# A change to a kernel

A Trainium2 kernel in Tile for eight cores. Each change is traced through the code before it is run; then its result is given, and at the end why.

## The inputs

From the reference program:

~~~python
kernel_name = 'mk_sandwich_d2_jaxref_r8_e1bb50'
~~~

The reference program's inputs, by name, type and shape, before any split over the cores:

~~~text
L0_attn_data: bfloat16 [2, 1024, 128]
L0_attn_W_qkv: bfloat16 [128, 3072]
L0_attn_b_qkv: bfloat16 [3072]
L0_attn_W_out: bfloat16 [1024, 128]
L0_attn_b_out: bfloat16 [128]
L0_ffn_enc_W: bfloat16 [128, 256]
L0_ffn_enc_b: bfloat16 [256]
L0_ffn_s2c_W: bfloat16 [256, 64]
L0_ffn_s2c_b: bfloat16 [64]
L0_ffn_rW1: bfloat16 [64, 64]
L0_ffn_rb1: bfloat16 [64]
L0_ffn_rW2: bfloat16 [64, 8]
L0_ffn_rb2: bfloat16 [8]
L0_ffn_We1: bfloat16 [8, 64, 128]
L0_ffn_be1: bfloat16 [8, 128]
L0_ffn_We2: bfloat16 [8, 128, 64]
L0_ffn_be2: bfloat16 [8, 64]
L0_ffn_c2s_W: bfloat16 [64, 256]
L0_ffn_c2s_b: bfloat16 [256]
L0_ffn_dec_W: bfloat16 [256, 128]
L0_ffn_dec_b: bfloat16 [128]
L0_ffn_ln_g: bfloat16 [128]
L0_ffn_ln_b: bfloat16 [128]
L1_attn_w_qkv: bfloat16 [384, 128]
L1_attn_b_qkv: bfloat16 [384]
L1_attn_w_o: bfloat16 [128, 128]
L1_attn_b_o: bfloat16 [128]
L1_ffn_Wr: bfloat16 [128, 8]
L1_ffn_W1: bfloat16 [8, 128, 512]
L1_ffn_b1: bfloat16 [8, 512]
L1_ffn_W2: bfloat16 [8, 512, 128]
L1_ffn_b2: bfloat16 [8, 128]
~~~

## The kernel

This version passes the check below.

~~~python
import numpy as np
import ml_dtypes
import concourse.bass as bass
import concourse.tile as tile
from concourse import mybir
F32 = mybir.dt.float32
BF = mybir.dt.bfloat16
HF = mybir.dt.float16
I32 = mybir.dt.int32
U32 = mybir.dt.uint32
AF = mybir.ActivationFunctionType
ALU = mybir.AluOpType
AX = mybir.AxisListType
PSUM = bass.MemoryType.PSUM
def input_shard_spec():
    return {"L0_attn_data": ("core_a", None, None)}
SAFE = 60.0
def kernel(tc, ins, outs):
    nc = tc.nc
    out = outs[0]
    x = ins["L0_attn_data"]
    eye = np.eye(128, dtype=np.float32)
    hm = (np.arange(128)[:, None] % 8 == np.arange(128)[None, :] % 8).astype(np.float32)
    c_ident = nc.inline_tensor(eye.astype(np.float16), name="own_ident")
    blk = (np.arange(128)[:, None] // 32 == np.arange(4)[None, :]).astype(np.float32)
    c_misc = nc.inline_tensor(np.concatenate([eye, hm, blk], axis=1).astype(ml_dtypes.bfloat16), name="own_misc")
    with (
        tc.tile_pool(name="wp", bufs=1) as wp,
        tc.tile_pool(name="wk", bufs=2) as wk,
        tc.tile_pool(name="sm", bufs=4) as sm,
    ):
        def row1(ap):
            return ap.rearrange("(a n) -> a n", a=1)
        xk = wp.tile([128, 8, 128], BF, name="xk")
        xs = x[0].rearrange("(p b) d -> p b d", p=128)
        for hh, eng in ((0, nc.sync), (1, nc.scalar)):
            eng.dma_start(out=xk[:, hh * 4:hh * 4 + 4, :], in_=xs[:, hh * 4:hh * 4 + 4, :])
        pid = nc.partition_id()
        grp = pid // 4
        qi = pid % 4
        wqkv = wp.tile([128, 3, 256], BF, name="wqkv")
        nc.sync.dma_start(
            out=wqkv[:],
            in_=ins["L0_attn_W_qkv"][:, :].rearrange("d (s c) -> d s c", s=3)[:, :, bass.ds(qi * 256, 256)],
        )
        ident = wp.tile([128, 128], HF, name="ident")
        nc.sync.dma_start(out=ident[:], in_=c_ident[:, :])
        bq = ins["L0_attn_b_qkv"]
        bcolb = wp.tile([128, 2], BF, name="bcolb")
        nc.sync.dma_start(out=bcolb[:], in_=bq[0:1024].rearrange("(n w) -> w n", w=128)[:, bass.ds(qi * 2, 2)])
        bvb = wp.tile([128, 4, 64], BF, name="bvb")
        nc.sync.dma_start(
            out=bvb[:].rearrange("p h d -> p (h d)"), in_=row1(bq[2048:3072])[:, bass.ds(qi * 256, 256)].to_broadcast([128, 256]),
        )
        dum = wp.tile([1, 4], F32, name="dum")
        ones = wp.tile([1, 256], BF, name="ones")
        nc.gpsimd.memset(ones[:], 1.0)
        wrm = wp.tile([128, 512], HF, name="wrm")
        nc.gpsimd.memset(wrm[:], 0.0)
        vA = wp.tile([128, 8, 4, 65], HF, name="vA")
        nc.gpsimd.memset(vA[:, :, :, 64:65], 1.0)
        nc.scalar.activation(dum[0:1, 0:1], ones[0:1, 0:1], AF.Exp)
        mhalf = wp.tile([128, 4], F32, name="mhalf")
        nc.gpsimd.memset(mhalf[:], -0.5)
        wout = wp.tile([128, 2, 128], BF, name="wout")
        wo_all = ins["L0_attn_W_out"][:, :].rearrange("(j p) d -> p j d", p=128)
        nc.sync.dma_start(out=wout[:], in_=wo_all[:, bass.ds(qi * 2, 2), :])
        misc = wp.tile([128, 260], BF, name="misc")
        nc.sync.dma_start(out=misc[:], in_=c_misc[:, :])
        identb = misc[:, 0:128]
        hmask = misc[:, 128:256]
        blk32 = misc[:, 256:260]
        xo = wp.tile([128, 2, 128], BF, name="xo")
        nc.sync.dma_start(
            out=xo[:],
            in_=x[0].rearrange("(p q b) d -> p q b d", p=128, q=4)[:, bass.ds(qi, 1), :, :],
        )
        rows = wp.tile([1, 2048], BF, name="rows")
        ro = {}
        o = 0
        def addrow(key, ap, n):
            nonlocal o
            ro[key] = (o, n)
            nc.sync.dma_start(out=rows[0:1, o:o + n], in_=ap)
            o += n
        def R(key, i=0, w=None):
            a, n = ro[key]
            w = n if w is None else w
            return rows[0:1, a + i * w:a + i * w + w]
        addrow("b_out", row1(ins["L0_attn_b_out"][:]), 128)
        addrow("enc_b", row1(ins["L0_ffn_enc_b"][:]), 256)
        addrow("s2c_b", row1(ins["L0_ffn_s2c_b"][:]), 64)
        addrow("be2", ins["L0_ffn_be2"][:, :].rearrange("(a e) m -> a (e m)", a=1), 512)
        addrow("c2s_b", row1(ins["L0_ffn_c2s_b"][:]), 256)
        addrow("dec_b", row1(ins["L0_ffn_dec_b"][:]), 128)
        addrow("b1qkv", row1(ins["L1_attn_b_qkv"][:]), 384)
        addrow("b_o", row1(ins["L1_attn_b_o"][:]), 128)
        b2 = wp.tile([128, 128], BF, name="b2")
        g32 = wp.tile([128, 2, 32], HF, name="g32")
        encw = wp.tile([128, 256], BF, name="encw")
        s2cw = wp.tile([128, 2, 64], BF, name="s2cw")
        rw1 = wp.tile([128, 64], BF, name="rw1")
        rw2 = wp.tile([65, 8], BF, name="rw2")
        we1 = wp.tile([128, 8, 128], BF, name="we1")
        we2 = wp.tile([128, 8, 64], BF, name="we2")
        c2sw = wp.tile([128, 256], BF, name="c2sw")
        decw = wp.tile([128, 2, 128], BF, name="decw")
        lng = wp.tile([128, 2, 128], BF, name="lng")
        wqkv1 = wp.tile([128, 3, 128], BF, name="wqkv1")
        wo1 = wp.tile([128, 128], BF, name="wo1")
        wr = wp.tile([128, 8], BF, name="wr")
        w1 = wp.tile([128, 8, 512], HF, name="w1")
        w1a = wp.tile([128, 8, 512], BF, name="w1a")
        w1b = wp.tile([128, 8, 512], BF, name="w1b")
        w2 = wp.tile([128, 8, 4, 128], BF, name="w2")
        send = wp.tile([128, 8, 258], HF, name="send")
        recv = wp.tile([128, 8, 258], HF, name="recv")
        wall = wp.tile([128, 3072], BF, name="wall")
        woall = wp.tile([64, 16, 128], BF, name="woall")
        ball = wp.tile([1, 3072], BF, name="ball")
        def late_loads():
            q = nc.sync
            for t in (rw1, we1):
                nc.gpsimd.memset(t[64:128], 0.0)
            q.dma_start(out=wall[:], in_=ins["L0_attn_W_qkv"][:, :])
            q.dma_start(out=woall[:], in_=ins["L0_attn_W_out"][:, :].rearrange("(h p) d -> p h d", p=64))
            q.dma_start(out=ball[:], in_=row1(bq[:]))
            q.dma_start(out=encw[:], in_=ins["L0_ffn_enc_W"][:, :])
            q.dma_start(out=s2cw[:], in_=ins["L0_ffn_s2c_W"][:, :].rearrange("(j p) d -> p j d", p=128))
            q.dma_start(out=rw1[0:64, :], in_=ins["L0_ffn_rW1"][:, :])
            q.dma_start(out=rw1[64:65, :], in_=row1(ins["L0_ffn_rb1"][:]))
            q.dma_start(out=rw2[0:64, :], in_=ins["L0_ffn_rW2"][:, :])
            q.dma_start(out=rw2[64:65, :], in_=row1(ins["L0_ffn_rb2"][:]))
            q.dma_start(out=we1[0:64, :, :], in_=ins["L0_ffn_We1"][:, :, :].rearrange("e m h -> m e h"))
            q.dma_start(out=we1[64:65, :, :].rearrange("a e h -> a (e h)"), in_=ins["L0_ffn_be1"][:, :].rearrange("(a e) h -> a (e h)", a=1))
            q.dma_start(out=we2[:], in_=ins["L0_ffn_We2"][:, :, :].rearrange("e h m -> h e m"))
            for a in range(2):
                q.dma_start(out=c2sw[a * 64:(a + 1) * 64, :], in_=ins["L0_ffn_c2s_W"][:, :])
            q.dma_start(out=decw[:], in_=ins["L0_ffn_dec_W"][:, :].rearrange("(j p) d -> p j d", p=128))
            for i, k in enumerate(("L0_ffn_ln_g", "L0_ffn_ln_b")):
                q.dma_start(out=lng[:, i, :], in_=row1(ins[k][:]).to_broadcast([128, 128]))
            q.dma_start(out=wqkv1[:], in_=ins["L1_attn_w_qkv"][:, :].rearrange("(j p) d -> p j d", p=128))
            q.dma_start(out=wo1[:], in_=ins["L1_attn_w_o"][:, :])
            q.dma_start(out=wr[:], in_=ins["L1_ffn_Wr"][:, :])
            W1 = ins["L1_ffn_W1"]
            q.dma_start(out=w1a[1:128, :, :], in_=W1[:, 1:128, :].rearrange("e d h -> d e h"))
            q.dma_start(out=w1a[0:1, :, :].rearrange("a e h -> a (e h)"), in_=ins["L1_ffn_b1"][:, :].rearrange("(a e) h -> a (e h)", a=1))
            nc.gpsimd.memset(ct[64:128, :], 0.0)
            nc.gpsimd.memset(ct[64:65, :], 1.0)
            nc.gpsimd.memset(rt[64:65, :], 1.0)
            nc.gpsimd.memset(g32[:], 0.0)
            nc.gpsimd.memset(b2[:], 0.0)
            for k in range(4):
                q.dma_start(out=b2[k * 32:k * 32 + 8, :], in_=ins["L1_ffn_b2"][:, :])
            nc.gpsimd.memset(w1b[0:1, :, :], 0.0)
            q.dma_start(out=w1b[1:128, :, :], in_=W1[:, 0:1, :].rearrange("e a h -> a e h").to_broadcast([127, 8, 512]))
            for e in range(8):
                nc.gpsimd.tensor_tensor(w1[:, e, :], w1a[:, e, :], w1b[:, e, :], ALU.subtract)
            q.dma_start(out=w2[:], in_=ins["L1_ffn_W2"][:, :, :].rearrange("e (n p) d -> p e n d", p=128))
        ct = wp.tile([128, 256], HF, name="ct")
        rt = wp.tile([65, 256], HF, name="rt")
        iota = wp.tile([128, 8], U32, name="iota")
        nc.gpsimd.iota(iota[:], [[1, 8]], base=0, channel_multiplier=0)
        def moments(src, n, tag):
            st = sm.tile([128, n, 6], F32, name="st_" + tag)
            mv = sm.tile([128, n, 2], F32, name="mv_" + tag)
            for b in range(n):
                nc.vector.bn_stats(st[:, b, :], src(b))
            for b in range(n):
                nc.vector.bn_aggr(mv[:, b, :], st[:, b, :])
            return mv
        def rsqrt(var, n, tag):
            rs = sm.tile([128, n], F32, name="rs_" + tag)
            v = sm.tile([128, n], F32, name="v_" + tag)
            nc.vector.tensor_scalar(v[:], var, 1e-5, None, ALU.add)
            nc.gpsimd.tensor_tensor(rs[:], v[:], mhalf[:, 0:n], ALU.pow)
            return rs
        def stats(src, n, tag):
            mv = moments(src, n, tag)
            return mv, rsqrt(mv[:, :, 1], n, tag)
        def norm(dst, src, mv, rs, b):
            nc.vector.tensor_scalar(dst, src, mv[:, b, 0:1], rs[:, b:b + 1], ALU.subtract, ALU.mult)
        ET = mybir.EngineType
        order = tc.manual_schedule(engines={ET.PE, ET.Activation, ET.DVE, ET.Pool})
        order.__enter__()
        pool_y = tc.tile_pool(name="psY", bufs=1, space=PSUM)
        psY = pool_y.__enter__()
        with (
            tc.tile_pool(name="psS", bufs=2, space=PSUM) as psS,
            tc.tile_pool(name="psO", bufs=1, space=PSUM) as psO,
            tc.tile_pool(name="psP", bufs=2, space=PSUM) as psP,
            tc.tile_pool(name="pp", bufs=3) as pp,
        ):
            def keep_warm(n):
                t = psP.tile([128, 512], F32, name="warm0", tag="p")
                for i in range(n):
                    nc.tensor.matmul(t[:], wrm[:, 0:128], wrm[:])
            xnT = wp.tile([128, 1024], HF, name="xnT")
            keep_warm(9)
            st01 = [stats(lambda b: xk[:, g * 4 + b, :], 4, "a%d" % g) for g in range(2)]
            bcol = wp.tile([128, 2], F32, name="bcol")
            nc.gpsimd.tensor_copy(bcol[:], bcolb[:])
            nc.gpsimd.memset(send[:], 0.0)
            qT = wp.tile([128, 4, 2, 256], HF, name="qT")
            kT = wp.tile([128, 2, 1024], HF, name="kT")
            def proj_k(j, g, eng):
                k_ps = psP.tile([128, 512], F32, name="k_ps", tag="p")
                nc.tensor.matmul(k_ps[:], wqkv[:, 1, j * 128:(j + 1) * 128], xnT[:, g * 512:(g + 1) * 512])
                if eng == 0:
                    nc.scalar.copy(kT[:, j, g * 512:(g + 1) * 512], k_ps[:])
                else:
                    nc.vector.tensor_copy(kT[:, j, g * 512:(g + 1) * 512], k_ps[:])
            xns, tps = [], []
            for g in range(2):
                mv, rs = st01[g]
                xn = wp.tile([128, 4, 128], HF, name="xn%d" % g)
                nmr = sm.tile([128, 1], F32, name="nmr%d" % g)
                nc.vector.scalar_tensor_tensor(nmr[:], mv[:, 3, 0:1], -1.0, rs[:, 3:4], ALU.mult, ALU.mult)
                for b in range(3):
                    norm(xn[:, b, :], xk[:, g * 4 + b, :], mv, rs, b)
                nc.scalar.activation(xn[:, 3, :], xk[:, g * 4 + 3, :], AF.Identity, bias=nmr[:], scale=rs[:, 3:4])
                tp = psP.tile([128, 512], HF, name="tp", tag="p")
                for b in (0, 1, 3, 2):
                    if g == 1 and b == 3:
                        proj_k(0, 0, 0)
                    nc.tensor.transpose(tp[:, b * 128:(b + 1) * 128], xn[:, b, :], ident[:])
                if g == 0:
                    keep_warm(4)
                    nc.scalar.copy(xnT[:, 0:512], tp[:])
                else:
                    nc.vector.tensor_copy(xnT[:, 512:1024], tp[:])
            def chunk(c):
                return (qi + (1 + c)) % 4 if c < 3 else qi
            def proj_q(c, j):
                q_ps = psP.tile([128, 256], F32, name="q_ps", tag="p")
                nc.tensor.matmul(q_ps[:], wqkv[:, 0, j * 128:(j + 1) * 128], xnT[:, bass.ds(chunk(c) * 256, 256)])
                nc.vector.tensor_scalar(qT[:, c, j, :], q_ps[:], bcol[:, j:j + 1], None, ALU.add)
            def proj_v(k2):
                ps, tag = ((psY, "yps"), (psO, "ops"), (psP, "p"), (psP, "p"))[k2]
                v_ps = ps.tile([128, 2, 4, 64], F32, name="v_ps", tag=tag)
                for k in range(2):
                    kb = k2 * 2 + k
                    nc.tensor.matmul(v_ps[:, k, :, :], xnT[:, kb * 128:(kb + 1) * 128], wqkv[:, 2, :])
                nc.vector.tensor_tensor(
                    vA[:, k2 * 2:k2 * 2 + 2, :, 0:64], v_ps[:], bvb[:].unsqueeze(1).to_broadcast([128, 2, 4, 64]), ALU.add,
                )
            S, P, O, Y, ON, OT = {}, {}, {}, {}, {}, {}
            def emit_S(g, dummies=0):
                u, cc = divmod(g, 4)
                c, j = divmod(u, 2)
                t = S[g] = psS.tile([128, 2, 2, 256], F32, name="S")
                for i in range(dummies):
                    nc.tensor.matmul(t[:, 0, :, :].rearrange("p k q -> p (k q)"), wrm[:, 0:128], wrm[:])
                for k in range(2):
                    kb = cc * 2 + k
                    for h in range(2):
                        nc.tensor.matmul(
                            t[:, h, k, :],
                            kT[h * 64:(h + 1) * 64, j, kb * 128:(kb + 1) * 128],
                            qT[h * 64:(h + 1) * 64, c, j, :],
                        )
            def emit_exp(g):
                u, cc = divmod(g, 4)
                if cc == 0:
                    P[u] = pp.tile([128, 2, 8, 256], BF, name="P")
                nc.scalar.activation(P[u][:, :, cc * 2:cc * 2 + 2, :], S.pop(g)[:], AF.Exp, scale=0.125)
            def emit_AV(g):
                u, cc = divmod(g, 4)
                c, j = divmod(u, 2)
                if cc == 0:
                    O[u] = psO.tile([128, 4, 65], F32, name="ops", tag="ops")
                for k in range(2):
                    kb = cc * 2 + k
                    for h in range(2):
                        for qb in range(2):
                            nc.tensor.matmul(
                                O[u][:, qb * 2 + h, :],
                                P[u][:, h, kb, qb * 128:(qb + 1) * 128],
                                vA[:, kb, j * 2 + h, :],
                                start=(kb == 0 and h == 0 and qb == 0), stop=(kb == 7), skip_group_check=True,
                            )
            def post1(u):
                ops = O.pop(u)
                ri = sm.tile([128, 4], F32, name="ri")
                nc.vector.reciprocal(ri[:], ops[:, :, 64])
                on = ON[u] = wk.tile([128, 4, 64], HF, name="on")
                nc.vector.tensor_tensor(on[:], ops[:, :, 0:64], ri[:].unsqueeze(2).to_broadcast([128, 4, 64]), ALU.mult)
            def post2(u, ps=None, tag="p"):
                on = ON.pop(u)
                tp = (ps or psP).tile([128, 256], HF, name="otp", tag=tag)
                for qb in range(2):
                    nc.tensor.transpose(tp[:, qb * 128:(qb + 1) * 128], on[:, qb * 2:qb * 2 + 2, :].rearrange("p a b -> p (a b)"), ident[:])
                oT = OT[u] = wk.tile([128, 256], HF, name="oT")
                nc.vector.tensor_copy(oT[:], tp[:])
            def post3(u):
                c, j = divmod(u, 2)
                oT = OT.pop(u)
                if j == 0:
                    Y[c] = psY.tile([128, 2, 128], F32, name="yps", tag="yps")
                for qb in range(2):
                    nc.tensor.matmul(
                        Y[c][:, qb, :], oT[:, qb * 128:(qb + 1) * 128], wout[:, j, :],
                        start=(j == 0 and qb == 0), stop=(j == 1), skip_group_check=True,
                    )
                if j == 1 and c < 3:
                    nc.vector.tensor_copy(
                        send[:, bass.ds(grp * 4 + chunk(c), 1), 0:256].rearrange("p a f -> p (a f)"),
                        Y[c][:].rearrange("p a b -> p (a b)"),
                    )
            mq = wp.tile([128, 4, 2], F32, name="mq")
            mm = wp.tile([128, 4], F32, name="mm")
            def bound_q(c):
                nc.vector.tensor_reduce(mq[:, c, :], qT[:, c, :, :], axis=AX.X, op=ALU.max, apply_absolute_value=True)
            mk = wp.tile([128, 2, 2], F32, name="mk")
            def bound_k(j, i):
                nc.vector.tensor_reduce(
                    mk[:, i, j:j + 1], kT[:, j, i * 512:(i + 1) * 512], axis=AX.X, op=ALU.max, apply_absolute_value=True,
                )
            hsel = wp.tile([128, 2], F32, name="hsel")
            nc.gpsimd.memset(hsel[:], 0.0)
            nc.gpsimd.memset(hsel[0:64, 0:1], 1.0)
            nc.gpsimd.memset(hsel[64:128, 1:2], 1.0)
            onec = wp.tile([128, 1], F32, name="onec")
            nc.gpsimd.memset(onec[:], 1.0)
            msq = wp.tile([128, 2, 4], F32, name="msq")
            def bound1():
                nc.vector.tensor_reduce(mm[:, 0:2], mq[:].rearrange("p c j -> p j c"), axis=AX.X, op=ALU.max)
                nc.vector.tensor_tensor(mm[:, 2:4], mk[:, 0, :], mk[:, 1, :], ALU.max)
                for i in range(2):
                    nc.vector.scalar_tensor_tensor(msq[:, i, :], mm[:], hsel[:, i:i + 1], mm[:], ALU.mult, ALU.mult)
            def bound2():
                nrm = psP.tile([1, 2, 4], F32, name="nrm", tag="p")
                nc.tensor.matmul(nrm[:].rearrange("a i c -> a (i c)"), onec[:], msq[:].rearrange("p i c -> p (i c)"))
                qn = sm.tile([1, 2, 2], F32, name="qn")
                nc.vector.tensor_copy(qn[:], nrm[:, :, 0:2])
                prod = sm.tile([1, 2, 2], F32, name="prod")
                nc.vector.tensor_tensor(prod[:], qn[:], nrm[:, :, 2:4], ALU.mult)
                ok = sm.tile([1, 4], F32, name="okf")
                nc.vector.tensor_scalar(ok[:], prod[:].rearrange("a i c -> a (i c)"), (8.0 * SAFE) ** 2, None, ALU.is_le)
                allok = sm.tile([1, 1], F32, name="allok")
                nc.vector.tensor_reduce(allok[:], ok[:], axis=AX.X, op=ALU.min)
                nc.vector.tensor_scalar(
                    send[0:1, :, 256:257].rearrange("a s f -> a (s f)"), allok[:].to_broadcast([1, 8]), -1.0, 1.0, ALU.mult, ALU.add,
                )
            def add_recv():
                yf = Y[3][:].rearrange("p a b -> p (a b)")
                for b in range(2):
                    nc.tensor.matmul(Y[3][:, b, :], ones[0:1, 0:128], R("b_out"), start=False, stop=False, skip_group_check=True)
                for s in range(4):
                    nc.tensor.matmul(
                        yf, ident[:], recv[:, bass.ds(grp * 4 + s, 1), 0:256].rearrange("p a f -> p (a f)"),
                        start=False, stop=False, skip_group_check=True,
                    )
            def exchange():
                with tc.collective(replica_groups=[list(range(8))], shared_outs=[recv[:]], sems=1) as cc:
                    (rsem,) = cc.sems
                    cc.remote_dma_broadcast_einops(recv[:], send[:], remote_sem=rsem, rearrange="R p S f -> S p R f")
                    cc.wait_inc(rsem, 16, acquire=[recv[:]])
            w1T = wp.tile([128, 3, 128], BF, name="w1T")
            woT = wp.tile([128, 128], BF, name="woT")
            wop = wp.tile([128, 128], BF, name="wop")
            def prep_l1():
                tw = psP.tile([128, 3, 128], BF, name="tw", tag="p")
                for s in range(3):
                    nc.tensor.transpose(tw[:, s, :], wqkv1[:, s, :], identb)
                nc.scalar.copy(w1T[:], tw[:])
                nc.gpsimd.tensor_copy(wop[:].rearrange("d (j h) -> d h j", h=8), wo1[:].rearrange("d (h j) -> d h j", h=8))
                two = psP.tile([128, 128], BF, name="two", tag="p")
                nc.tensor.transpose(two[:], wop[:], identb)
                nc.scalar.copy(woT[:], two[:])
            nmx = wp.tile([128, 2], F32, name="nmx")
            vxe = wp.tile([128, 2], F32, name="vxe")
            xo64 = wp.tile([128, 2, 128], F32, name="xo64")
            def stats_xo():
                mvx = moments(lambda b: xo[:, b, :], 2, "xo")
                nc.vector.tensor_scalar(nmx[:], mvx[:, :, 0], -1.0, None, ALU.mult)
                nc.vector.tensor_scalar(vxe[:], mvx[:, :, 1], 1e-5, None, ALU.add)
                nc.vector.tensor_scalar(xo64[:], xo[:], 1.0 / 64, None, ALU.mult)
            fill = {g: [] for g in range(40)}
            proj_q(0, 0)
            proj_k(0, 1, 0)
            proj_v(0)
            proj_v(1)
            emit_S(0)
            emit_S(1)
            proj_q(0, 1)
            proj_k(1, 0, 1)
            fill[0] += [lambda: proj_v(2), late_loads]
            fill[1] += [lambda: proj_v(3)]
            fill[2] += [lambda: proj_k(1, 1, 1)]
            av = {30: 31}
            for a in range(30):
                av[a] = a // 2 * 2 + 2
            for u in range(7):
                fill[4 * u + 4] += [lambda u=u: post1(u)]
                fill[4 * u + 6] += [lambda u=u: post2(u)]
                fill[4 * u + 8 if u < 6 else 31] += [lambda u=u: post3(u)]
            for c, j, st in ((1, 0, 5), (1, 1, 7), (2, 0, 11), (2, 1, 15), (3, 0, 19), (3, 1, 21)):
                fill[st] += [lambda c=c, j=j: proj_q(c, j)]
            for st, j, i in ((11, 0, 0), (13, 0, 1), (14, 1, 0), (15, 1, 1)):
                fill[st] += [lambda j=j, i=i: bound_k(j, i)]
            for st, c in ((17, 0), (19, 1), (21, 2), (23, 3)):
                fill[st] += [lambda c=c: bound_q(c)]
            fill[25] += [bound1]
            fill[26] += [bound2]
            fill[27] += [stats_xo]
            fill[28] += [exchange]
            for g in range(32):
                emit_exp(g)
                first = g < 4
                if first:
                    emit_S(g + 2)
                for f in fill[g] if g < 2 else []:
                    f()
                for a in range(31):
                    if av[a] == g:
                        emit_AV(a)
                for f in fill[g] if g >= 2 else []:
                    f()
                if not first and g < 30:
                    emit_S(g + 2)
            emit_AV(31)
            flag = wp.tile([1, 1], I32, name="flag")
            nc.vector.tensor_reduce(flag[:], recv[0:1, :, 256], axis=AX.X, op=ALU.max)
            post1(7)
            prep_l1()
            add_recv()
            yps = Y[3]
        unsafe = nc.values_load(
            flag[0:1, 0:1], min_val=0, max_val=1, skip_runtime_bounds_check_because="the flag is a maximum over zeros and ones",
        )
        with tc.If(unsafe != 0):
            with (
                tc.tile_pool(name="fbS", bufs=1, space=PSUM) as fbS,
                tc.tile_pool(name="fbP", bufs=2, space=PSUM) as fbP,
                tc.tile_pool(name="fbO", bufs=1, space=PSUM) as fbO,
                tc.tile_pool(name="fbs", bufs=2) as fbs,
                tc.tile_pool(name="fb1", bufs=1) as fb1,
            ):
                nc.vector.memset(ON[7][:], 0.0)
                for b in range(2):
                    nc.tensor.matmul(yps[:, b, :], ones[0:1, 0:128], R("b_out"), start=(b == 0), stop=False, skip_group_check=True)
                with tc.For_i(0, 16) as h:
                    qh = fb1.tile([64, 256], F32, name="qh")
                    kh = fb1.tile([64, 1024], F32, name="kh")
                    vh = fb1.tile([128, 8, 64], BF, name="vh")
                    t = fbP.tile([64, 256], F32, name="fq", tag="f")
                    nc.tensor.matmul(t[:], ball[0:1, bass.ds(h * 64, 64)], ones[0:1, :], start=True, stop=False)
                    nc.tensor.matmul(t[:], wall[:, bass.ds(h * 64, 64)], xnT[:, bass.ds(qi * 256, 256)], start=False, stop=True)
                    nc.vector.tensor_copy(qh[:], t[:])
                    for g in range(2):
                        t = fbP.tile([64, 512], F32, name="fk", tag="f")
                        nc.tensor.matmul(t[:], wall[:, bass.ds(h * 64 + 1024, 64)], xnT[:, g * 512:(g + 1) * 512])
                        nc.vector.tensor_copy(kh[:, g * 512:(g + 1) * 512], t[:])
                    t = fbP.tile([128, 8, 64], F32, name="fv", tag="f")
                    for kb in range(8):
                        nc.tensor.matmul(t[:, kb, :], ones[0:1, 0:128], ball[0:1, bass.ds(h * 64 + 2048, 64)], start=True, stop=False)
                        nc.tensor.matmul(t[:, kb, :], xnT[:, kb * 128:(kb + 1) * 128], wall[:, bass.ds(h * 64 + 2048, 64)], start=False, stop=True)
                    nc.vector.tensor_copy(vh[:], t[:])
                    for b in range(2):
                        sc = fbS.tile([128, 1024], F32, name="fsc")
                        for g in range(2):
                            nc.tensor.matmul(sc[:, g * 512:(g + 1) * 512], qh[:, b * 128:(b + 1) * 128], kh[:, g * 512:(g + 1) * 512])
                        mx = fbs.tile([128, 1], F32, name="fmx")
                        nc.vector.tensor_reduce(mx[:], sc[:], axis=AX.X, op=ALU.max)
                        nm = fbs.tile([128, 1], F32, name="fnm")
                        nc.vector.tensor_scalar(nm[:], mx[:], -0.125, None, ALU.mult)
                        pr = fbs.tile([128, 1024], HF, name="fpr")
                        ssum = fbs.tile([128, 1], F32, name="fsum")
                        nc.scalar.activation(pr[:], sc[:], AF.Exp, bias=nm[:], scale=0.125, accum_out=ssum[:])
                        ri = fbs.tile([128, 1], F32, name="fri")
                        nc.vector.reciprocal(ri[:], ssum[:])
                        pt = fbs.tile([128, 8, 128], HF, name="fpt")
                        for g in range(2):
                            t = fbP.tile([128, 4, 128], HF, name="ftp", tag="f")
                            for kb in range(4):
                                nc.tensor.transpose(t[:, kb, :], pr[:, (g * 4 + kb) * 128:(g * 4 + kb + 1) * 128], ident[:])
                            nc.vector.tensor_copy(pt[:, g * 4:g * 4 + 4, :], t[:])
                        o = fbO.tile([128, 64], F32, name="fo")
                        for kb in range(8):
                            nc.tensor.matmul(o[:], pt[:, kb, :], vh[:, kb, :], start=(kb == 0), stop=(kb == 7))
                        on = fbs.tile([128, 64], HF, name="fon")
                        nc.vector.tensor_scalar(on[:], o[:], ri[:], None, ALU.mult)
                        t = fbP.tile([64, 128], HF, name="fot", tag="f")
                        nc.tensor.transpose(t[:], on[:], ident[:])
                        ot = fbs.tile([64, 128], HF, name="fotS")
                        nc.vector.tensor_copy(ot[:], t[:])
                        nc.tensor.matmul(
                            yps[:, b, :], ot[:], woall[:, bass.ds(h, 1), :].rearrange("p a d -> p (a d)"),
                            start=False, stop=False, skip_group_check=True,
                        )
        if True:
            nc.scalar.activation(dum[0:1, 1:2], ones[0:1, 0:1], AF.Sigmoid)
            n4 = wp.tile([128, 2, 128], HF, name="n4")
            nc.gpsimd.memset(n4[:, :, 0:1], 1.0)
            def warm(t, n, src=None):
                src = wrm if src is None else src
                for i in range(n):
                    nc.tensor.matmul(t, src[:, 0:t.shape[0]], src[:, 0:t.shape[1]])
            def mid(y, base, tag, n=None, during=None):
                X, nm, ve, X64 = base
                mv = moments(lambda b: y[:, b, :], 2, tag)
                def col(name):
                    return sm.tile([128, 2], F32, name=name + "_" + tag)
                v, rs, rv, nmu, cov, vv, ve2, rs2, nm2 = [col(k) for k in ("v", "rs", "rv", "nmu", "cov", "vv", "ve", "rs2", "nm2")]
                nc.vector.tensor_scalar(v[:], mv[:, :, 1], 1e-5, None, ALU.add)
                nc.gpsimd.tensor_tensor(rs[:], v[:], mhalf[:, 0:2], ALU.pow)
                nc.vector.tensor_scalar(nmu[:], mv[:, :, 0], -1.0, None, ALU.mult)
                nc.vector.reciprocal(rv[:], v[:])
                junk = wk.tile([128, 2, 128], BF, name="junk")
                def covar(b):
                    nc.vector.scalar_tensor_tensor(
                        junk[:, b, :], y[:, b, :], mv[:, b, 0:1], X64[:, b, :], ALU.subtract, ALU.mult, accum_out=cov[:, b:b + 1],
                    )
                covar(0)
                nc.vector.tensor_tensor(vv[:], mv[:, :, 1], rv[:], ALU.mult)
                covar(1)
                if during is not None:
                    during(junk[:].rearrange("p b d -> p (b d)"))
                nc.vector.tensor_tensor(vv[:], vv[:], ve[:], ALU.add)
                for b in range(2):
                    nc.vector.scalar_tensor_tensor(ve2[:, b:b + 1], cov[:, b:b + 1], rs[:, b:b + 1], vv[:, b:b + 1], ALU.mult, ALU.add)
                nc.gpsimd.tensor_tensor(rs2[:], ve2[:], mhalf[:, 0:2], ALU.pow)
                for b in range(2):
                    nc.vector.scalar_tensor_tensor(nm2[:, b:b + 1], nmu[:, b:b + 1], rs[:, b:b + 1], nm[:, b:b + 1], ALU.mult, ALU.add)
                xx = wp.tile([128, 2, 128], F32, name="x_" + tag)
                for b in range(2):
                    nc.vector.scalar_tensor_tensor(xx[:, b, :], y[:, b, :], rs[:, b:b + 1], X[:, b, :], ALU.mult, ALU.add)
                last = n is not None
                lo = 1 if last else 0
                if last:
                    x64 = wk.tile([128, 2, 128], F32, name="xc")
                    for b in range(2):
                        nc.scalar.activation(x64[:, b, :], xx[:, b, :], AF.Identity, bias=nm2[:, b:b + 1])
                if n is None:
                    n = wk.tile([128, 2, 128], HF, name="n_" + tag)
                for b in range(2):
                    nc.vector.tensor_scalar(n[:, b, lo:], xx[:, b, lo:], nm2[:, b:b + 1], rs2[:, b:b + 1], ALU.add, ALU.mult)
                if not last:
                    x64 = wk.tile([128, 2, 128], F32, name="x64_" + tag)
                    nc.scalar.activation(x64[:], xx[:], AF.Copy, scale=1.0 / 64)
                return (xx, nm2, ve2, x64), n, rs2
        def transposed(ps, n, tag, fill=None):
            tp = ps.tile([128, 256], HF, name="tp_" + tag, tag="a")
            nT = wk.tile([128, 256], HF, name="nT_" + tag)
            for b in range(2):
                nc.tensor.transpose(tp[:, b * 128:(b + 1) * 128], n[:, b, :], ident[:])
            nc.vector.tensor_copy(nT[:], tp[:])
            if fill is not None:
                warm(fill, 3)
            return nT
        def gates(lg, dt, tag, sigmoid, between=lambda: None):
            mx = sm.tile([128, 2, 8], F32, name="mx_" + tag)
            ix = sm.tile([128, 2, 8], U32, name="ix_" + tag)
            for b in range(2):
                nc.vector.max(mx[:, b, :], lg[:, b, :])
            d = sm.tile([128, 2], F32, name="d_" + tag)
            nc.vector.scalar_tensor_tensor(d[:], mx[:, :, 0], -1.0, mx[:, :, 1], ALU.mult, ALU.subtract)
            for b in range(2):
                nc.vector.max_index(ix[:, b, :], mx[:, b, :], lg[:, b, :])
            if not sigmoid:
                nc.vector.tensor_scalar(d[:], d[:], 0.5, None, ALU.mult)
            t = sm.tile([128, 2, 8], F32, name="t_" + tag)
            between()
            for b in range(2):
                nc.scalar.activation(
                    t[:, b, :], lg[:, b, :], AF.Sigmoid if sigmoid else AF.Tanh, bias=d[:, b:b + 1], scale=2.0 if sigmoid else 1.0,
                )
            e = sm.tile([128, 2, 2, 8], F32, name="e_" + tag)
            nc.vector.tensor_tensor(
                e[:], iota[:].unsqueeze(1).unsqueeze(1).to_broadcast([128, 2, 2, 8]),
                ix[:, :, 0:2].unsqueeze(3).to_broadcast([128, 2, 2, 8]), ALU.is_equal,
            )
            m = sm.tile([128, 2, 8], F32, name="m_" + tag)
            nc.vector.tensor_tensor(m[:], e[:, :, 0, :], e[:, :, 1, :], ALU.add)
            g = sm.tile([128, 2, 8], dt, name="g_" + tag)
            if sigmoid:
                nc.vector.tensor_tensor(g[:], t[:], m[:], ALU.mult)
            else:
                nc.vector.tensor_scalar(m[:], m[:], 0.5, None, ALU.mult)
                nc.vector.scalar_tensor_tensor(g[:], t[:], 1.0, m[:], ALU.add, ALU.mult)
            return g
        on1 = ones[0:1, 0:128]
        with (
            tc.tile_pool(name="psA", bufs=2, space=PSUM) as psA,
            tc.tile_pool(name="psB", bufs=2, space=PSUM) as psB,
            tc.tile_pool(name="psH", bufs=2, space=PSUM) as psH,
            tc.tile_pool(name="psW2", bufs=1, space=PSUM) as psW,
        ):
            wt = psW.tile([128, 256], F32, name="warm_c")
            post2(7, psA, "a")
            warm(wt[:], 4)
            post3(7)
            warm(wt[:], 7)
            enc = [psB.tile([128, 256], F32, name="enc%d" % i, tag="b") for i in range(2)]
            for i in range(2):
                nc.tensor.matmul(enc[i][:], R("enc_b", i, 128), ones[0:1, :], start=True, stop=False)
            sp = [wk.tile([128, 256], HF, name="sp%d" % i) for i in range(2)]
            eos = []
            for hf in range(2):
                eo = psH.tile([128, 2, 4, 64], F32, name="eo", tag="h")
                for b in range(2):
                    nc.tensor.matmul(eo[:, b, :, :], on1, R("be2", hf, 256), start=(b == 0), stop=False, skip_group_check=True)
                eos.append(eo)
            ct_ps = psA.tile([64, 256], F32, name="ct_ps", tag="a")
            nc.tensor.matmul(ct_ps[:], R("s2c_b"), ones[0:1, :], start=True, stop=False)
            b1, n2, _ = mid(yps, (xo, nmx, vxe, xo64), "a", during=lambda t: warm(wt[:], 9, t))
            n2T = transposed(psA, n2, "c", wt[:])
            for i in range(2):
                nc.tensor.matmul(enc[i][:], encw[:, i * 128:(i + 1) * 128], n2T[:], start=False, stop=True)
                nc.scalar.activation(sp[i][:], enc[i][:], AF.Sigmoid)
            warm(wt[:], 3)
            for i in range(2):
                nc.tensor.matmul(ct_ps[:], s2cw[:, i, :], sp[i][:], start=False, stop=(i == 1))
            nc.vector.tensor_copy(ct[0:64, :], ct_ps[:])
            r_ps = psA.tile([64, 256], F32, name="r_ps", tag="a")
            warm(wt[:], 5)
            nc.tensor.matmul(r_ps[:], rw1[:], ct[:])
            nc.scalar.activation(rt[0:64, :], r_ps[:], AF.Tanh)
            hT = wk.tile([128, 8, 256], HF, name="hT")
            hp = []
            def emit_h0(e2):
                ps, tag = (psY, "yps") if e2 == 2 else (psB, "b")
                h_ps = ps.tile([128, 2, 256], F32, name="h_ps", tag=tag)
                for e in range(2):
                    nc.tensor.matmul(h_ps[:, e, :], we1[:, e2 * 2 + e, :], ct[:])
                hp.append(h_ps)
            def relu(e2):
                if e2 == 0:
                    nc.vector.tensor_scalar(hT[:, 0:2, :], hp[0][:], 0.0, None, ALU.max)
                else:
                    nc.scalar.activation(hT[:, e2 * 2:e2 * 2 + 2, :], hp[e2][:], AF.Relu)
            emit_h0(0)
            relu(0)
            emit_h0(1)
            relu(1)
            lg = psA.tile([128, 2, 8], F32, name="lg", tag="a")
            for b in range(2):
                nc.tensor.matmul(lg[:, b, :], rt[:, b * 128:(b + 1) * 128], rw2[:])
            emit_h0(2)
            emit_h0(3)
            g = gates(lg, HF, "m0", True, lambda: relu(2))
            relu(3)
            of_ps = psA.tile([128, 256], F32, name="of_ps", tag="a")
            eg = wk.tile([128, 2, 8, 64], HF, name="eg")
            for hf in range(2):
                if hf == 1:
                    smp = [ps.tile([128, 256], F32, name="sm%d" % i, tag=tag) for i, (ps, tag) in enumerate(((psB, "b"), (psY, "yps")))]
                    for i in range(2):
                        nc.tensor.matmul(smp[i][:], R("c2s_b", i, 128), ones[0:1, :], start=True, stop=False)
                    warm(wt[:], 2)
                for b in range(2):
                    for e in range(4):
                        nc.tensor.matmul(
                            eos[hf][:, b, e, :], hT[:, hf * 4 + e, b * 128:(b + 1) * 128], we2[:, hf * 4 + e, :],
                            start=False, stop=True, skip_group_check=True,
                        )
                for b in range(2):
                    nc.vector.tensor_tensor(
                        eg[:, b, hf * 4:hf * 4 + 4, :], eos[hf][:, b, :, :],
                        g[:, b, hf * 4:hf * 4 + 4].unsqueeze(2).to_broadcast([128, 4, 64]), ALU.mult,
                    )
            warm(wt[:], 4)
            for hf in range(2):
                for b in range(2):
                    for e in range(hf * 4, hf * 4 + 4, 2):
                        nc.tensor.matmul(
                            of_ps[:, b * 128:(b + 1) * 128], eg[:, b, e:e + 2, :].rearrange("p a m -> p (a m)"), ident[:],
                            start=(hf == 0 and b == 0 and e == 0), stop=(e == 6), skip_group_check=True,
                        )
            of = wk.tile([128, 256], HF, name="of")
            nc.vector.tensor_copy(of[:], of_ps[:])
            sp2 = [wk.tile([128, 256], HF, name="sp2%d" % i) for i in range(2)]
            de_ps = psA.tile([128, 2, 128], F32, name="de_ps", tag="a")
            for b in range(2):
                nc.tensor.matmul(de_ps[:, b, :], on1, R("dec_b"), start=(b == 0), stop=False, skip_group_check=True)
            warm(wt[:], 2)
            for i in range(2):
                nc.tensor.matmul(smp[i][:], c2sw[:, i * 128:(i + 1) * 128], of[:], start=False, stop=True)
                nc.scalar.activation(sp2[i][:], smp[i][:], AF.Sigmoid)
            warm(wt[:], 2)
            for i in range(2):
                for b in range(2):
                    nc.tensor.matmul(de_ps[:, b, :], sp2[i][:, b * 128:(b + 1) * 128], decw[:, i, :], start=False, stop=(i == 1), skip_group_check=True)
            kvp = [psB.tile([128, 256], F32, name="kv%d" % b, tag="b") for b in range(2)]
            for b in range(2):
                nc.tensor.matmul(kvp[b][:], on1, R("b1qkv")[:, 128:384], start=True, stop=False)
            q_ps = psH.tile([128, 256], F32, name="q1_ps", tag="h")
            nc.tensor.matmul(q_ps[:], R("b1qkv")[:, 0:128], ones[0:1, :], start=True, stop=False)
            y1_ps = psH.tile([128, 2, 128], F32, name="y1_ps", tag="h")
            for b in range(2):
                nc.tensor.matmul(y1_ps[:, b, :], on1, R("b_o"), start=(b == 0), stop=False, skip_group_check=True)
            warm(wt[:], 24)
            de = wk.tile([128, 2, 128], F32, name="de")
            nc.scalar.activation(de[:], de_ps[:], AF.Sigmoid)
            nc.scalar.activation(dum[0:1, 2:3], de[0:1, 0, 0:1], AF.Gelu)
            mv, rs = stats(lambda b: de[:, b, :], 2, "d")
            w = wk.tile([128, 2, 128], F32, name="w")
            z = wk.tile([128, 2, 128], F32, name="z")
            for b in range(2):
                nc.vector.scalar_tensor_tensor(w[:, b, :], de[:, b, :], mv[:, b, 0:1], lng[:, 0, :], ALU.subtract, ALU.mult)
            for b in range(2):
                nc.vector.scalar_tensor_tensor(z[:, b, :], w[:, b, :], rs[:, b:b + 1], lng[:, 1, :], ALU.mult, ALU.add)
            b2x, n3, _ = mid(z, b1, "b", during=lambda t: warm(wt[:], 13, t))
            n3T = transposed(psA, n3, "f", wt[:])
            kv = [wk.tile([128, 256], HF, name="kvs%d" % b) for b in range(2)]
            for b in range(2):
                nc.tensor.matmul(kvp[b][:], n3T[:, b * 128:(b + 1) * 128], w1T[:, 1:3, :].rearrange("p a b -> p (a b)"), start=False, stop=True)
            nc.scalar.copy(kv[0][:], kvp[0][:])
            nc.vector.tensor_copy(kv[1][:], kvp[1][:])
            nc.tensor.matmul(q_ps[:], w1T[:, 0, :], n3T[:], start=False, stop=True)
            q1 = wk.tile([128, 256], HF, name="q1")
            KV_ps = psA.tile([128, 128], F32, name="KV_ps", tag="a")
            for b in range(2):
                nc.tensor.matmul(KV_ps[:], kv[b][:, 128:256], kv[b][:, 0:128], start=(b == 0), stop=(b == 1))
            KVf = wk.tile([128, 128], HF, name="KVf")
            nc.vector.scalar_tensor_tensor(KVf[:], KV_ps[:], 1.0 / 64, hmask, ALU.mult, ALU.mult)
            nc.scalar.activation(q1[:], q_ps[:], AF.Copy, scale=64.0)
            G_ps = psA.tile([128, 128], F32, name="G_ps", tag="a")
            warm(wt[:], 3)
            nc.tensor.matmul(G_ps[:], KVf[:], woT[:])
            warm(wt[:], 12)
            G = wk.tile([128, 128], HF, name="G")
            nc.vector.tensor_copy(G[:], G_ps[:])
            Ga = wp.tile([128, 8, 128], HF, name="Ga")
            with tc.collective(replica_groups=[list(range(8))], shared_outs=[Ga[:]], sems=1) as cc:
                (gsem,) = cc.sems
                cc.remote_dma_broadcast_einops(Ga[:], G[:], remote_sem=gsem, repeat="R p f -> S p R f")
                cc.wait_inc(gsem, 16, acquire=[Ga[:]])
            for b in range(2):
                for s in range(4):
                    nc.tensor.matmul(
                        y1_ps[:, b, :], q1[:, b * 128:(b + 1) * 128],
                        Ga[:, bass.ds(grp * 4 + s, 1), :].rearrange("p a f -> p (a f)"),
                        start=False, stop=(s == 3), skip_group_check=True,
                    )
            warm(wt[:], 26)
            b3, _, n4rs = mid(y1_ps, b2x, "g", n4)
        pool_y.__exit__(None, None, None)
        with (
            tc.tile_pool(name="psG", bufs=3, space=PSUM) as psG,
            tc.tile_pool(name="gp", bufs=4) as gp,
            tc.tile_pool(name="psE", bufs=2, space=PSUM) as psE,
        ):
            n4l = wk.tile([128, 2, 128], HF, name="n4l")
            n4c = b3[3]
            def low(b):
                nc.vector.scalar_tensor_tensor(n4l[:, b, :], n4c[:, b, :], n4rs[:, b:b + 1], n4[:, b, :], ALU.mult, ALU.subtract)
            low(0)
            n4T = transposed(psE, n4, "h")
            low(1)
            acc = wp.tile([128, 2, 128], F32, name="acc")
            def emit_h(e):
                h = psG.tile([128, 4, 256], F32, name="h1", tag="g")
                for n in range(4):
                    nc.tensor.matmul(h[:, n, :], w1[:, e, n * 128:(n + 1) * 128], n4T[:])
                return h
            def emit_gelu(h):
                ge = gp.tile([128, 4, 256], HF, name="ge")
                nc.scalar.activation(ge[:], h[:], AF.Gelu)
                return ge
            def emit_y(e, ge):
                ye = psE.tile([128, 4 if e == 3 else 2, 128], F32, name="ye", tag="a")
                for b in range(2):
                    for n in range(4):
                        nc.tensor.matmul(ye[:, b, :], ge[:, n, b * 128:(b + 1) * 128], w2[:, e, n, :], start=(n == 0), stop=(n == 3))
                if e == 3:
                    for b in range(2):
                        nc.tensor.matmul(ye[:, 2 + b, :], gD[:, b, :, :].rearrange("p k r -> p (k r)"), b2[:])
                for b in range(2):
                    if e == 0:
                        nc.vector.tensor_scalar(acc[:, b, :], ye[:, b, :], g1[:, b, e:e + 1], None, ALU.mult)
                    else:
                        nc.vector.scalar_tensor_tensor(acc[:, b, :], ye[:, b, :], g1[:, b, e:e + 1], acc[:, b, :], ALU.mult, ALU.add)
                if e == 3:
                    nc.vector.tensor_tensor(acc[:], ye[:, 2:4, :], acc[:], ALU.add)
            ges = {}
            ges[0] = emit_gelu(emit_h(0))
            tpl = psE.tile([128, 256], HF, name="tp_l", tag="a")
            n4lT = wk.tile([128, 256], HF, name="nT_l")
            for b in range(2):
                nc.tensor.transpose(tpl[:, b * 128:(b + 1) * 128], n4l[:, b, :], ident[:])
            nc.vector.tensor_copy(n4lT[:], tpl[:])
            h1 = emit_h(1)
            lg1 = psE.tile([128, 2, 8], F32, name="lg1", tag="a")
            for b in range(2):
                for a, nT in enumerate((n4T, n4lT)):
                    nc.tensor.matmul(lg1[:, b, :], nT[:, b * 128:(b + 1) * 128], wr[:], start=(a == 0), stop=(a == 1))
            ges[1] = emit_gelu(h1)
            g1 = gates(lg1, F32, "m1", False)
            ges[2] = emit_gelu(emit_h(2))
            gT = wk.tile([128, 2, 32], HF, name="gT")
            gD = wk.tile([128, 2, 4, 32], HF, name="gD")
            xf = wk.tile([128, 2, 128], F32, name="xf")
            for e in range(8):
                emit_y(e, ges.pop(e))
                if e < 5:
                    ges[e + 3] = emit_gelu(emit_h(e + 3))
                if e == 1:
                    nc.vector.tensor_copy(g32[:, :, 0:8], g1[:])
                    nc.vector.transpose(gT[:].rearrange("p b c -> p (b c)"), g32[:].rearrange("p b c -> p (b c)"))
                    nc.vector.tensor_tensor(
                        gD[:], gT[:].unsqueeze(2).to_broadcast([128, 2, 4, 32]),
                        blk32.unsqueeze(1).unsqueeze(3).to_broadcast([128, 2, 4, 32]), ALU.mult,
                    )
                    sh = sm.tile([128, 2], F32, name="sh")
                    nc.vector.tensor_tensor(sh[:], b3[1][:], nmx[:], ALU.subtract)
                    for b in range(2):
                        nc.vector.tensor_scalar(xf[:, b, :], b3[0][:, b, :], sh[:, b:b + 1], None, ALU.add)
            mv, rs = stats(lambda b: acc[:, b, :], 2, "i")
            ac = wk.tile([128, 2, 128], F32, name="ac")
            for b in range(2):
                nc.vector.tensor_scalar(ac[:, b, :], acc[:, b, :], mv[:, b, 0:1], None, ALU.subtract)
            x4 = wp.tile([128, 2, 128], BF, name="x4")
            for b in range(2):
                nc.vector.scalar_tensor_tensor(x4[:, b, :], ac[:, b, :], rs[:, b:b + 1], xf[:, b, :], ALU.mult, ALU.add)
            xa = wp.tile([128, 8, 256], BF, name="xa")
            xf4 = x4[:].rearrange("p b d -> p (b d)")
            quarters = [slice(i * 32, i * 32 + 32) for i in range(4)]
            ov = out.rearrange("n (p b) d -> p n (b d)", p=128)
            with tc.collective(replica_groups=[list(range(8))], shared_outs=[xa[:]], sems=4) as cc:
                for h, sem in zip(quarters, cc.sems):
                    cc.remote_dma_broadcast_einops(xa[h], xf4[h], remote_sem=sem, repeat="R p f -> S p R f")
                for i, (h, sem) in enumerate(zip(quarters, cc.sems)):
                    cc.wait_inc(sem, 16, acquire=[xa[h]])
                    (nc.sync, nc.scalar)[i % 2].dma_start(
                        out=ov[h], in_=xa[h].rearrange("p (n r) f -> p n (r f)", n=2),
                    )
        order.__exit__(None, None, None)
~~~

## The check

Each version is built for the chip and then run in the instruction-level simulator with its race detector on. The run must end, and the outputs must be finite and agree with the reference within bounds. A version can fail by a data race, a semaphore race, a deadlock, NaN or inf, wrong values, a read of memory that it has not written, or a refusal by the build. The simulator fills memory that was never written with NaN and refuses most reads of bytes that still belong to an earlier tile. Tile gives a tile its slot at its first write; tiles of one tag take their slots in the order in which the code first writes them, while other ready work may be reordered; a deadlock over slots is found when the kernel is built.

## Change 1, to the kernel above

~~~diff
--- before.py
+++ after.py
@@ -342,10 +342,11 @@
                 nc.vector.tensor_scalar(
                     send[0:1, :, 256:257].rearrange("a s f -> a (s f)"), allok[:].to_broadcast([1, 8]), -1.0, 1.0, ALU.mult, ALU.add,
                 )
+            def add_bout():
+                for b in range(2):
+                    nc.tensor.matmul(Y[3][:, b, :], ones[0:1, 0:128], R("b_out"), start=False, stop=False, skip_group_check=True)
             def add_recv():
                 yf = Y[3][:].rearrange("p a b -> p (a b)")
-                for b in range(2):
-                    nc.tensor.matmul(Y[3][:, b, :], ones[0:1, 0:128], R("b_out"), start=False, stop=False, skip_group_check=True)
                 for s in range(4):
                     nc.tensor.matmul(
                         yf, ident[:], recv[:, bass.ds(grp * 4 + s, 1), 0:256].rearrange("p a f -> p (a f)"),
@@ -359,13 +360,13 @@
             w1T = wp.tile([128, 3, 128], BF, name="w1T")
             woT = wp.tile([128, 128], BF, name="woT")
             wop = wp.tile([128, 128], BF, name="wop")
-            def prep_l1():
-                tw = psP.tile([128, 3, 128], BF, name="tw", tag="p")
+            nc.gpsimd.tensor_copy(wop[:].rearrange("d (j h) -> d h j", h=8), wo1[:].rearrange("d (h j) -> d h j", h=8))
+            def prep_l1(ps, tag):
+                tw = ps.tile([128, 3, 128], BF, name="tw", tag=tag)
                 for s in range(3):
                     nc.tensor.transpose(tw[:, s, :], wqkv1[:, s, :], identb)
                 nc.scalar.copy(w1T[:], tw[:])
-                nc.gpsimd.tensor_copy(wop[:].rearrange("d (j h) -> d h j", h=8), wo1[:].rearrange("d (h j) -> d h j", h=8))
-                two = psP.tile([128, 128], BF, name="two", tag="p")
+                two = ps.tile([128, 128], BF, name="two", tag=tag)
                 nc.tensor.transpose(two[:], wop[:], identb)
                 nc.scalar.copy(woT[:], two[:])
             nmx = wp.tile([128, 2], F32, name="nmx")
@@ -423,8 +424,7 @@
             flag = wp.tile([1, 1], I32, name="flag")
             nc.vector.tensor_reduce(flag[:], recv[0:1, :, 256], axis=AX.X, op=ALU.max)
             post1(7)
-            prep_l1()
-            add_recv()
+            add_bout()
             yps = Y[3]
         unsafe = nc.values_load(
             flag[0:1, 0:1], min_val=0, max_val=1, skip_runtime_bounds_check_because="the flag is a maximum over zeros and ones",
@@ -438,6 +438,7 @@
                 tc.tile_pool(name="fb1", bufs=1) as fb1,
             ):
                 nc.vector.memset(ON[7][:], 0.0)
+                nc.vector.memset(recv[:, :, 0:256], 0.0)
                 for b in range(2):
                     nc.tensor.matmul(yps[:, b, :], ones[0:1, 0:128], R("b_out"), start=(b == 0), stop=False, skip_group_check=True)
                 with tc.For_i(0, 16) as h:
@@ -589,9 +590,10 @@
         ):
             wt = psW.tile([128, 256], F32, name="warm_c")
             post2(7, psA, "a")
-            warm(wt[:], 4)
+            add_recv()
             post3(7)
-            warm(wt[:], 7)
+            prep_l1(psA, "a")
+            warm(wt[:], 5)
             enc = [psB.tile([128, 256], F32, name="enc%d" % i, tag="b") for i in range(2)]
             for i in range(2):
                 nc.tensor.matmul(enc[i][:], R("enc_b", i, 128), ones[0:1, :], start=True, stop=False)
~~~

### Trace

1. The diff, hunk by hunk.
   - Hunk 1 splits `add_recv`. The two `b_out` matmuls into `Y[3]` (psY, tag "yps") become `add_bout`, and the four identity matmuls over `recv` stay.
   - Hunk 2 takes the Pool copy `wop <- wo1` out of the body of `prep_l1` and sets it at the level of the enclosing block. `prep_l1` gets parameters `(ps, tag)` for `tw` and `two`.
   - Hunk 3 replaces the calls `prep_l1()` and `add_recv()` by `add_bout()`.
   - Hunk 4 adds a DVE memset of `recv[:, :, 0:256]` inside the `If`.
   - Hunk 5 calls `add_recv()` between `post2(7, psA, "a")` and `post3(7)`, then `prep_l1(psA, "a")`, and the warm counts go from 4 and 7 to a single 5.

2. Hunk 1 and 3, `add_bout`. Is `Y[3]` open when it runs? `Y[3]` is allocated in `post3(6)`, since u=6 gives c=3, j=0. That sits in `fill[31]`, which is run in the loop before `emit_AV(31)` and `add_bout()`. Its first matmul has `start=(j == 0 and qb == 0)`, which clears the bits of the bank. The b=0 and b=1 writes of `post3(6)` then set them, so `start=False` in `add_bout` adds. The operands `ones` [1,128] and `rows` [1,128] are BF on one partition. This closes.

3. Hunk 5, the order of sums. After the `If`, TensorE runs two transposes of `post2(7)`, four `add_recv` matmuls, then `post3(7)` with `stop=True`. The matmuls of `add_recv` and `post3(7)` are additions with `start=False` into the bank of `Y[3]`, so the sum is the same as before in any of these orders. `recv` was acquired by `cc.wait_inc(rsem, 16, acquire=[recv[:]])` in `exchange`, at `fill[28]`, before all of these. The bank stays allocated because `pool_y` is exited only later. This closes.

4. Hunk 4, the fallback branch. Previously `add_recv` came before the `If`, and the restart with `start=(b == 0)` threw its sums away. Now it comes after, so would the received partials be added to the full fallback result? `nc.vector.memset(recv[:, :, 0:256], 0.0)` makes the four slots zero, so it adds 4 × 0. `ON[7]` is zeroed as well, so `post3(7)` adds zero too. Column 256, the flag, is left alone, and the flag was reduced before. `b_out` is entered once by the restart inside the branch, after `add_bout`'s copy was discarded. An HF memset in SBUF is legal on DVE. This closes with that line.

5. Hunk 5, slots of psA tag "a", two slots. First writes go in this order: `otp`, `tw`, `two`, `ct_ps`.
   - `otp` is released after the DVE copy to `oT`.
   - `tw` takes slot 1 and is released by the ACT copy to `w1T`.
   - `two` takes slot 0 after the `oT` copy, which `post3(7)`'s matmuls, earlier on TensorE, already needed.
   - `ct_ps` takes slot 1 after the `w1T` copy.

   No wait points backwards, since ACT's two copies depend only on transposes already issued before them. `tw` is 3 × 128 × 2 = 768 bytes in one bank. The banks total psA 2 + psB 2 + psH 2 + psW 1 + psY 1 = 8. This closes.

6. Hunk 5, the readers of the prepared weights. `w1T` is first read in the `kvp` matmuls and `woT` in the `G_ps` matmul, both far after `prep_l1(psA, "a")`. This closes.

7. Hunk 2, the moved copy. The line
   `nc.gpsimd.tensor_copy(wop[:].rearrange(...), wo1[:].rearrange(...))`
   is no longer inside a function. It is traced when the `with` body reaches it, after the definition of `exchange` and before `def prep_l1`. Who has written `wo1` by then? A search of the code finds one writer: `q.dma_start(out=wo1[:], in_=ins["L1_attn_w_o"][:, :])`, inside `late_loads`.

8. When does `late_loads` run? Its definition emits nothing. Its only use is `fill[0] += [lambda: proj_v(2), late_loads]`, and entries of `fill[0]` are called in the g=0 trip of `for g in range(32):` by `for f in fill[g] if g < 2 else []: f()`. That loop stands below the moved copy, and so do `stats_xo`, the `fill` table and the first `proj_q(0, 0)`. In program order the sequence is: `wo1 = wp.tile(...)`, the Pool copy reading `wo1`, and only later the DMA that writes `wo1`.

9. Could Tile reorder so that the DMA comes first? Dependencies come from the access history in traced order. At the copy there is no earlier write of `wo1`, hence no read-after-write edge. The later DMA gets an edge the other way, to wait for the copy. Pool is also among the engines of `tc.manual_schedule`. No schedule puts the load ahead of the read.

10. Does anything else fill those bytes? The `late_loads` memsets touch `rw1`, `we1`, `ct`, `rt`, `g32`, `b2` and `w1b`, not `wo1`. `wo1` is a wp tile with `bufs=1` of its own name, so no earlier tile supplies data. The copy reads all 128 × 128 elements of a tile with no first write, which therefore has not even a slot when it is read. In the passing version the copy was in `prep_l1()`, called after the loop and so after the DMA. By contrast `w1T`'s source `wqkv1` is still read inside `prep_l1`, after its load.

11. How does this show? The fault is a read of unwritten memory, met either when the tile without a slot is accessed or as the copy executes. NaN in `woT`, `G` and the output would be only the later consequence if the read went through. A data race is not the form, as the order read-then-write is tracked. The printed lines do not show which stage reports it.

12. Weighing: the accumulation moves, the zeroing of `recv` and the psA slots all hold. The hoisted `wop` copy precedes the only write of `wo1` on every schedule and on every core, early in the kernel. The forecast is a failure by a read of memory never written; NaN further on is the next likeliest label.

Verdict before the run: it reads memory that it has not written, or goes out of bounds (chance of passing: 3 in 100).

### Result

The version read memory that it had not written, or went out of bounds.

~~~text
concourse.bass_interp.WorkerFailure: Worker process crashed during simulation: 1 (exit code 1), 2 (exit code 1), 3 (exit code 1), 4 (exit code 1), 5 (exit code 1), 6 (exit code 1), 7 (exit code 1), 8 (exit code 1)
Worker 1 raised RuntimeError: Attempt to read data for sbuf tensor wo1_158 (id: 32) accessed memory that's uninitialized
(The other workers' errors are in this exception's `raised`, and on stderr.)
~~~

## Trying a fix

Steps 7 to 10 found this fault: Worker 1's uninitialized read of `wo1_158` is the `wop` copy hoisted above `late_loads`. A repair must trace it after the `wo1` load but outside `prep_l1`; the end of `late_loads` keeps it early, behind the Pool work already there.

~~~diff
--- before.py
+++ after.py
@@ -158,4 +158,5 @@
                 nc.gpsimd.tensor_tensor(w1[:, e, :], w1a[:, e, :], w1b[:, e, :], ALU.subtract)
             q.dma_start(out=w2[:], in_=ins["L1_ffn_W2"][:, :, :].rearrange("e (n p) d -> p e n d", p=128))
+            nc.gpsimd.tensor_copy(wop[:].rearrange("d (j h) -> d h j", h=8), wo1[:].rearrange("d (h j) -> d h j", h=8))
         ct = wp.tile([128, 256], HF, name="ct")
         rt = wp.tile([65, 256], HF, name="rt")
@@ -361,5 +362,4 @@
             woT = wp.tile([128, 128], BF, name="woT")
             wop = wp.tile([128, 128], BF, name="wop")
-            nc.gpsimd.tensor_copy(wop[:].rearrange("d (j h) -> d h j", h=8), wo1[:].rearrange("d (h j) -> d h j", h=8))
             def prep_l1(ps, tag):
                 tw = ps.tile([128, 3, 128], BF, name="tw", tag=tag)
~~~

The copy now follows the `wo1` DMA in traced order and waits for it, and `prep_l1` reads `wop` much later. `wop` is bound before the loop calls `late_loads`, and no tile or byte is added. The remaining risk is a fault the early stop hid: the accumulation into `Y[3]` after the `If`, or the `recv` memset. The trace's checks of these appear to hold, so a pass is expected. Chance of passing: 90 in 100.

The patched version passed the check.

The run confirms that a copy traced behind the `wo1` load lets the check pass; the patched version was not run on a chip. The patch cures the fault and keeps the copy out of `prep_l1`. It gives up only the place before the loop, where the load of `wo1` was not yet traced, and puts the copy behind the eight `w1` subtractions. Directly after the `wo1` DMA would also be a place to mend. The fault itself asks only for a place after the load, so the copy need not be outside `prep_l1`, as the text before the run said; that place only keeps what the change set out to do. No run tested the other hunks alone.

## Why change 1 failed

The deciding rule comes from how Tile tracks dependencies: in straight code, of the writes to its tile, a read waits only for those traced before it, and a load traced later must wait for the read. In the passing kernel the copy sat inside `prep_l1`, called after the loop, so the load was an earlier write.

A chip would be harmed too: `wop` would take whatever bytes SBUF held, and `woT`, `G` and the output follow from it (not run).

The trace in hindsight. Steps 7 to 10 decided it.

Step 11 left open which stage reports the fault; the result settles that the program was built and the simulator refused the read.

The clause of step 10 "has not even a slot when it is read" did not show as a fault of its own: the build went through, and the simulator's read reached an SBUF tensor and found it uninitialized.

The closures of steps 2 to 6 agree with the patched version, which keeps those hunks; whether the fallback arm of step 4 was taken is not shown. No step rested on left-out lines.

To carry over. When an instruction is hoisted out of a helper function to the enclosing block, find where the writer of its operand is actually called, not where it is defined: here the load sat in a function run later from a `fill` list.
